# A change to a kernel

A Trainium2 kernel in raw Bass. Each change is traced through the code before it is run; then its result is given, and at the end why.

## The inputs

The reference program's inputs, by name, type and shape:

~~~text
L0_attn_hidden_states: float32 [16, 512, 256]
L0_attn_qkv_w: float32 [768, 256]
L0_attn_q_norm_w: float32 [256]
L0_attn_k_norm_w: float32 [256]
L0_attn_lr_proj_w: float32 [12, 256]
L0_attn_lr_proj_b: float32 [12]
L0_attn_w0: float32 [4, 128, 64]
L0_attn_w1: float32 [4, 64, 128]
L0_attn_w2: float32 [4, 128, 64]
L0_ffn_centroids: float32 [16, 256]
L0_ffn_expert_biases: float32 [16]
L0_ffn_Wr: float32 [16, 256, 256]
L0_ffn_br: float32 [16, 256]
L0_ffn_Ws: float32 [2, 256, 256]
L0_ffn_bs: float32 [2, 256]
L1_attn_gamma: float32 [256]
L1_attn_w_qkv: float32 [256, 3072]
L1_attn_w_out: float32 [1024, 256]
L1_ffn_weight: float32 [256, 256]
L1_ffn_alpha: float32 [1]
L1_ffn_bias: float32 [256]
~~~

## The kernel

This version passes the check below. Parts that the changes do not touch are left out, as marked.

~~~python
from contextlib import ExitStack
import concourse.bass as bass
from concourse import mybir
F32 = mybir.dt.float32
F32R = mybir.dt.float32r
ALU = mybir.AluOpType
ACT = mybir.ActivationFunctionType
AX = mybir.AxisListType
P = 128
D = 256
KD = D // P
NE = 16
NS = 2
FH, FD, FM = 4, 64, 128
H, DH = 16, 64
S = 512
TB = S // P
HP = H // 2
# ... lines 19 to 21 left out
class Step:
    def __init__(self, reg, scale, const):
        self.reg, self.scale, self.const = reg, scale, const
    def __add__(self, d):
        return Step(self.reg, self.scale, self.const + d)
    def slot(self, ring):
        assert self.reg is None or self.scale % ring == 0
        return self.const % ring
    def within(self, lo, hi):
        return True if self.reg is not None else lo <= self.const < hi
# ... lines 32 to 34 left out
def after(eng, sem, per, step, k):
    value = step.times(per, k)
    if step.reg is not None:
        assert step.scale * per + per * step.const + k > 0
        eng.wait_ge(sem, value)
    elif value > 0:
        eng.wait_ge(sem, value)
class Early:
    def __init__(self, nc, ctx):
# ... lines 44 to 47 left out
        self.wout = [w[:, n:n + m].rearrange("p (q n) -> p q n", q=HP) for w in self.halves]
        self.xT = [ctx.enter_context(nc.sbuf_tensor(f"xT_{p}", [P, KD, S], F32R)) for p in ("hi", "lo")]
        self.outs = ctx.enter_context(nc.sbuf_tensor("outs", [P, 2, S], F32))
        self.gamma1 = ctx.enter_context(nc.sbuf_tensor("gamma1", [P, KD], F32))
        self.xt_in, self.gamma_in, self.xh_act, self.xl_dve = [
            ctx.enter_context(nc.semaphore(n)) for n in ("xt_in", "gamma_in", "xh_act", "xl_dve")]
class Kept:
    def __init__(self, nc, ctx, tiles, jobs):
        def sb(name, shape, dt=F32):
            return ctx.enter_context(nc.sbuf_tensor(name, shape, dt))
# ... lines 58 to 66 left out
class Ahead:
    RING = 6
    def __init__(self, nc, ctx, io, part):
        self.acc = ctx.enter_context(nc.sbuf_tensor("acc_s", [P, self.RING, U, D], F32))
        self.x = ctx.enter_context(nc.sbuf_tensor("x_s", [P, self.RING, U, D], F32))
        self.a_in = [ctx.enter_context(nc.semaphore(f"a_in{i}_s")) for i in range(self.RING)]
# ... lines 73 to 98 left out
def need(eng, sem, per, n, k):
    if per * n + k > 0 and n >= 0:
        eng.wait_ge(sem, per * n + k)
def route(nc, io, rows, part, region, jobs, kept, ahead, wr, raw, bias_bc):
# ... lines 103 to 105 left out
    XR, XN, XT, RW = 3, 5, 8, 2
    spare = rows.shape[0] - NE * region
    with ExitStack() as ctx:
        def sb(name, shape, dt=F32):
            return ctx.enter_context(nc.sbuf_tensor(f"{name}_a", shape, dt))
        def sem(name):
            return ctx.enter_context(nc.semaphore(f"{name}_a"))
        def bank(name, n=1):
            return ctx.enter_context(nc.psum_tensor(f"{name}_a", [P, n, 512], F32))
# ... lines 115 to 128 left out
        before = sb("before", [P, P], F32R)
# ... lines 130 to 151 left out
        qn, acc = ahead.x[:, 0:2], ahead.x[:, 2:4]
# ... lines 153 to 173 left out
        small_in = [sem(f"small_in{i}") for i in range(7)]
        raw_in = [sem(f"raw_in{i}") for i in range(RW)]
        x_in = [sem(f"x_in{i}") for i in range(XR)]
        stored = [sem(f"stored{i}") for i in range(2)]
        sent = [sem(f"sent{i}") for i in range(XN)]
        (const_in, const_pool, const_dve, w1_act, wr_act, wr_dve, tern_dve, tern_pe, ln_dve, ln_pool, ln_act, t_pe,
         t_act, r_pe, r_act, r_dve, z_pool, zs_dve, zq_dve, q_pe, q_act, g_pe, g_act, g_dve, b_pe, b_act,
         rt_dve, rt_act, c_pe, tb_dve, ends_in) = map(sem, (
# ... lines 182 to 197 left out
        def _(sp):
# ... lines 199 to 221 left out
            for v in steps:
# ... lines 223 to 238 left out
                if 0 <= u < NU:
                    need(sp, b_act, 1, u, 1)
                    sp.dma_start(part[u], acc[:, u % 2]).then_inc(stored[u % 2], 16)
# ... lines 242 to 255 left out
        def _(g):
# ... lines 257 to 289 left out
            for v in steps:
                f2 = v + 2
                if 0 <= f2 < NU:
                    need(g, zs_dve, 1, f2, 1)
                    need(g, zq_dve, 3, f2 - 4, 1)
                    g.tensor_tensor(sums[:, f2 % 4, :, FH:FH + 1], sums[:, f2 % 4, :, FH:FH + 1], eps[:, 4:4 + U].unsqueeze(2),
                                    ALU.add).then_inc(z_pool, 1)
# ... lines 297 to 299 left out
                if v % 2 == 1 and 0 <= (v + 5) // 2 < GN:
# ... lines 301 to 303 left out
                    g.tensor_tensor(rstd[:, a % 2, 0], mv[:, a % 2, :, 1], eps[:, 0:TB], ALU.add).then_inc(ln_pool, 1)
# ... lines 305 to 308 left out
        def _(a):
# ... lines 310 to 317 left out
            for v in steps:
# ... lines 319 to 330 left out
                if 0 <= u < NU:
# ... lines 332 to 336 left out
                    a.activation(acc[:, u % 2].rearrange("p a b -> p (a b)"), psB[:, 0], ACT.Identity,
# ... lines 338 to 371 left out
        def _(v_):
# ... lines 373 to 378 left out
            def rest_of_weights():
                v.wait_ge(small_in[IN_S], 32)
                chain(v.tensor_tensor(wshare[:], raw_s[:, :, 0], raw_s[:, :, 1], ALU.add))
                chain(v.tensor_scalar(wshare[:], wshare[:], 1.0 / NS, None, ALU.mult))
                for k in range(KD):
                    chain(v.tensor_tensor(wshare[:, k, k * P:(k + 1) * P], wshare[:, k, k * P:(k + 1) * P], kept.ident[:], ALU.add))
                v.wait_ge(small_in[IN_B], 16 * NS * KD)
                chain(v.tensor_tensor(mean_b[:], raw_b[:, :, 0], raw_b[:, :, 1], ALU.add))
                chain(v.tensor_scalar(mean_b[:], mean_b[:], 1.0 / NS, None, ALU.mult))
            def ternary_delta():
                v.wait_ge(small_in[IN_T], 16)
                chain(v.tensor_reduce(delta[:, 0:1], raw_t[:].rearrange("p k n -> p (k n)"), AX.X, ALU.add, apply_absolute_value=True))
# ... lines 391 to 397 left out
            def hidden_product(u, p):
                c = 2 * u + p
                need(v, g_act, 1, c, 1)
                v.scalar_tensor_tensor(out=th[:, c % 8], in0=th[:, c % 8], scalar=1.0, in1=psG[:, :, 0:U * P],
                                       op0=ALU.add, op1=ALU.mult).then_inc(g_dve, 1)
# ... lines 403 to 414 left out
            def choose(q):
                s, r = small[:, q % 2], q % 2
                here = slice(q * TB, (q + 1) * TB)
                need(v, rt_act, 1, q, 1)
                route_op(q, 3, v.tensor_reduce(s[:, 1], expo[:, r], AX.X, ALU.add))
                route_op(q, 4, v.reciprocal(kept.share[0][:, here], s[:, 1]))
# ... lines 421 to 426 left out
            def choose_second(q):
                s, r = small[:, q % 2], q % 2
                here = slice(q * TB, (q + 1) * TB)
                route_op(q, 9, v.scalar_tensor_tensor(out=prob[:, r], in0=one[:, r, 0], scalar=-2.0, in1=prob[:, r],
                                                      op0=ALU.mult, op1=ALU.add))
# ... lines 432 to 436 left out
                route_op(q, 15, v.tensor_tensor(mask[:, r], one[:, r, 0], one[:, r, 1], ALU.add))
            def settle_places(q):
                r, here = q % 2, slice(q * TB, (q + 1) * TB)
                need(v, c_pe, 2, q, 1)
                route_op(q, 16, v.tensor_tensor(spot[:, r], psC[:, 0, 0:TB * NE].rearrange("p (t e) -> p t e", t=TB),
                                                in_tiles(ebase[:], TB), ALU.add))
                route_op(q, 17, v.tensor_tensor(one[:, r], one[:, r], spot[:, r].unsqueeze(1).to_broadcast([P, TOP, TB, NE]), ALU.mult))
                route_op(q, 18, v.tensor_reduce(kept.place_f[:, :, here], one[:, r], AX.X, ALU.add))
# ... lines 445 to 450 left out
            def make_tables():
                need(v, c_pe, 2, GN - 1, 2)
                tables(v.tensor_tensor(ends_u[:], psC[:, 0, 0:NE], ebase[:], ALU.add))
                tables(v.tensor_scalar(counts_i[:, 0:NE], psC[:, 0, 0:NE], float(P - 1), None, ALU.add))
                tables(v.tensor_scalar(counts_i[:, NE:2 * NE], counts_i[:, 0:NE], P.bit_length() - 1, None, ALU.arith_shift_right))
                tables(v.tensor_copy(tiles_f[:, 0], counts_i[:, NE:2 * NE]))
                tables(v.tensor_scalar(kept.step[:], tiles_f[:, 0], float(P), -float(region), ALU.mult, ALU.add))
                tables(v.tensor_tensor_scan(tiles_f[:, 1], masks[:, 2, 0:NE], tiles_f[:, 0], 0.0, ALU.mult, ALU.add))
# ... lines 459 to 462 left out
                v.tensor_reduce(jobs_f[:, 0], upto[:, 0], AX.X, ALU.add).then_inc(tb_dve, 1)
# ... lines 464 to 467 left out
                tables(v.tensor_reduce(jobs_f[:, 1], upto[:, 1], AX.X, ALU.add))
                tables(v.scalar_tensor_tensor(out=jobs_f[:, 2], in0=jobs_f[:, 0], scalar=float(region), in1=jcol[:, 2:4],
                                              op0=ALU.mult, op1=ALU.add))
                v.scalar_tensor_tensor(out=jobs_u[:, 1], in0=jobs_f[:, 1], scalar=-float(P), in1=jobs_f[:, 2],
                                       op0=ALU.mult, op1=ALU.add).then_inc(tb_dve, 1)
            def weights_low(c):
                if 0 <= c < 16:
                    at = weights_of_experts(c)
                    v.wait_ge(wr_act, c + 1)
# ... lines 477 to 483 stand in the diff
                    hidden_product(s, 0)
                if 0 <= f1 < NU:
                    need(v, z_pool, 2, f1, 2)
                    root = roots[:, f1 % 4]
                    v.scalar_tensor_tensor(out=qs[:, f1 % 4, 0], in0=root[:, :, FH:FH + 1].to_broadcast([P, U, FH]),
                                           scalar=1e-5, in1=root[:, :, 0:FH], op0=ALU.mult, op1=ALU.add).then_inc(zq_dve, 1)
                    need(v, zq_dve, 3, f1, 1)
                    v.reciprocal(qs[:, f1 % 4, 1], qs[:, f1 % 4, 0]).then_inc(zq_dve, 1)
                    need(v, zq_dve, 3, f1, 2)
                    need(v, q_pe, 1, f1 - 2, 1)
                    v.tensor_tensor(qn[:, f1 % 2].rearrange("p t (h d) -> p (t h) d", h=FH),
# ... lines 495 to 500 stand in the diff
                        v.wait_ge(const_in, 16 * 3)
                    at = f3 % GU * U
                    v.tensor_tensor(qw[:, f3 % 3], psR[:, :, 0:D], in_tiles(qw_bc[:], U), ALU.mult).then_inc(r_dve, 1)
                    v.tensor_tensor(score[:, f3 // GU % 2, at:at + U], psR[:, :, D:D + NE], in_tiles(ebias_bc[:], U),
                                    ALU.add).then_inc(r_dve, 1)
                if s % 2 == 1 and 0 <= (s + 5) // 2 < GN:
                    g = (s + 5) // 2
                    need(v, ln_pool, 2, g, 2)
                    v.scalar_tensor_tensor(out=rstd[:, g % 2, 2], in0=mv[:, g % 2, :, 0], scalar=-1.0, in1=rstd[:, g % 2, 1],
# ... lines 510 to 516 left out
                if 0 <= f3 < NU:
                    need(v, r_act, 3, f3, 3)
                    v.tensor_reduce(sums[:, f3 % 4, :, 0:FH], z2[:, f3 % 2].rearrange("p t (h d) -> p t h d", h=FH), AX.X,
                                    ALU.add).then_inc(zs_dve, 1)
# ... lines 521 to 548 left out
        def _(pe):
            pe.wait_ge(const_pool, POOL_CONST)
            def hidden(u, p):
# ... lines 552 to 557 left out
                for w, at in ((w0, 0), (w2, U * P)):
                    for j in range(2):
                        rows_j = slice(j * FD, (j + 1) * FD)
                        mm = pe.matmul(psG[:, j, at:at + U * P], w[rows_j, p],
                                       qt[rows_j, u % 2, p].rearrange("p a b -> p (a b)"), start=True, stop=True)
                mm.then_inc(g_pe, 1)
            for v in steps:
# ... lines 565 to 567 left out
                if 0 <= f4 < NU:
# ... lines 569 to 572 left out
                    for t in range(U):
                        for k in range(KD):
                            mm = pe.transpose(psT[:, 0, (t * KD + k) * P:(t * KD + k + 1) * P],
                                              xn[:, g % XN, at + t, k * P:(k + 1) * P], kept.ident[:])
                    mm.then_inc(t_pe, 1)
                if 0 <= f3 < NU:
# ... lines 579 to 583 left out
                    for t in range(U):
                        for k in range(KD):
                            mm = pe.matmul(psR[:, t, 0:D + NE], xt[:, f3 % XT, t, k], wq[:, k], start=(k == 0), stop=(k == KD - 1))
                    mm.then_inc(r_pe, 1)
                if v % 2 == 0 and 0 <= v // 2 < GN:
# ... lines 589 to 592 left out
                    for d in range(1, TB):
                        mm = pe.matmul(psC[:, 0, d * NE:TB * NE], every[:], picked[:, 0:(TB - d) * NE], start=False,
                                       stop=(d == TB - 1), skip_group_check=True)
                    mm.then_inc(c_pe, 1)
                if 0 <= v < NU:
                    hidden(v, 1)
                if 0 <= f1 < NU:
                    need(pe, zq_dve, 3, f1, 3)
                    need(pe, q_act, 1, f1 - 1, 1)
                    for p in range(FH // 2):
                        for t in range(U):
                            at = (p * U + t) * P
                            mm = pe.transpose(psQ[:, 0, at:at + P], qn[:, f1 % 2, t, p * P:(p + 1) * P], kept.ident[:])
                    mm.then_inc(q_pe, 1)
                if v % 2 == 0 and 0 <= v // 2 < GN:
# ... lines 608 to 611 left out
                    for d in range(1, TB):
                        mm = pe.matmul(psC[:, 0, 0:(TB - d) * NE], every[:], picked[:, d * NE:TB * NE], start=False,
                                       stop=(d == TB - 1), skip_group_check=True)
                    mm.then_inc(c_pe, 1)
                u = v - 1
                if 0 <= u < NU:
# ... lines 618 to 624 left out
                    rows_m = slice(m * P, (m + 1) * P)
# ... lines 626 to 629 left out
                    for j in range(2):
                        mm = pe.matmul(psB[j * FD:(j + 1) * FD, 0], w1[:, 2 * m + j], th[:, first:first + 3:2, j], start=False, stop=True,
                                       skip_group_check=True)
                    mm.then_inc(b_pe, 1)
# ... lines 634 to 636 left out
def experts(nc, io, rows, results, region, jobs, kept, ahead, second, wr, bias_bc):
    with ExitStack() as ctx:
        def sb(name, shape, dt=F32):
            return ctx.enter_context(nc.sbuf_tensor(f"{name}_e", shape, dt))
        def sem(name):
            return ctx.enter_context(nc.semaphore(f"{name}_e"))
        def bank(name, n=1):
            return ctx.enter_context(nc.psum_tensor(f"{name}_e", [P, n, 512], F32))
        XS = 12
# ... lines 646 to 651 left out
        psY = bank("psY", 3)
        x_in = [sem(f"x_in{i}") for i in range(XS)]
        y_out = [sem(f"y_out{i}") for i in range(4)]
        place_pool, t_pe, t_act, t_dve, y_pe, y_dve = map(sem, (
# ... lines 656 to 700 left out
        def _(g):
            g.tensor_copy(moved[:], kept.place_f[:]).then_inc(place_pool, 1)
            for e in range(1, NE):
# ... lines 704 to 706 left out
                g.tensor_tensor(moved[:], moved[:], shift[:], ALU.add).then_inc(place_pool, 1)
# ... lines 708 to 716 left out
        def _(v):
            weights = Offsets(mybir.EngineType.DVE, 0, (NE - 1) * D)
            for n in range(PAIRS + 1):
# ... lines 720 to 723 left out
                if m >= 0:
# ... lines 725 to 729 left out
                    for t in range(U):
                        v.tensor_tensor(ys[:, m % 4, t], psY[:, m % 3, t * D:(t + 1) * D], bias_bc[:, bass.ds(at[t], D)],
                                        ALU.add).then_inc(y_dve, 1)
        @block.tensor
        def _(pe):
            def turn(n):
                if n < PAIRS:
# ... lines 737 to 740 left out
                    for t in range(U):
                        j = n * U + t
                        for k in range(KD):
                            at = (t * KD + k) * P
                            mm = pe.transpose(psT[:, n % 2, at:at + P].bitcast(F32R), xs[:, j % XS, k * P:(k + 1) * P], kept.ident_r[:])
                    mm.then_inc(t_pe, 1)
# ... lines 747 to 749 left out
            for n in range(PAIRS):
# ... lines 751 to 754 left out
                for t in range(U):
# ... lines 756 to 758 left out
                    for k in range(KD):
# ... lines 760 to 763 left out
                        mm = pe.matmul(out, left[1], right[0], start=False, stop=(k == KD - 1))
                mm.then_inc(y_pe, 1)
def settle(nc, io, results, part, xT_dram, base_dram, early, kept, ahead, second, room):
    NU = part.shape[0]
    NW, W = NU // 2, 2 * U
    AR, YR, XR = ahead.RING, 6, 6
    LEAST = 1e-12 * float(D) ** -0.5
    with ExitStack() as ctx:
        def sb(name, shape, dt=F32):
            return ctx.enter_context(nc.sbuf_tensor(f"{name}_s", shape, dt))
        def sem(name):
            return ctx.enter_context(nc.semaphore(f"{name}_s"))
        def bank(name, n=1):
            return ctx.enter_context(nc.psum_tensor(f"{name}_s", [P, n, 512], F32))
        eps = sb("eps", [P, 2, W])
        acc, x, a_in = ahead.acc, ahead.x, ahead.a_in
# ... lines 780 to 793 left out
        y_in = [sem(f"y_in{i}") for i in range(YR)]
        stored = [sem(f"stored{i}") for i in range(2)]
        based = [sem(f"based{i}") for i in range(2)]
        (w_act, w_dve, gamma_dve, const_pool, s_dve, v_dve, f_dve, s_act, p_pe, x_act, t_pe, t_act, f_pe, o_dve) = map(sem, (
# ... lines 798 to 856 left out
        def _(a):
# ... lines 858 to 866 left out
            for w in range(NW + 1):
# ... lines 868 to 881 left out
                if w < NW:
                    need(a, v_dve, 1, w, 1)
# ... lines 884 to 892 left out
        def _(v):
# ... lines 894 to 897 left out
            v.tensor_scalar(early.gamma1[:], early.gamma1[:], 1.0, None, ALU.add).then_inc(gamma_dve, 1)
            v.wait_ge(gamma_dve, 1)
            def split_low(i):
                source, (hi, lo), k = second.pieces[i]
                v.wait_ge(w_act, i + 1)
                if k is None:
# ... lines 904 to 907 left out
            def finish(u):
                if 0 <= u < NU:
# ... lines 910 to 912 left out
                    for t in range(U):
                        v.scalar_tensor_tensor(out=base[:, u % 2, t], in0=psF[:, u % 2, t * D:(t + 1) * D], scalar=factor(u, GAIN, t),
                                               in1=x1[:, u % XR, t], op0=ALU.mult, op1=ALU.add).then_inc(o_dve, 1)
            def gathered(u):
# ... lines 917 to 922 left out
                for t in range(U):
                    n = u * U + t
                    v.scalar_tensor_tensor(out=acc[:, u % AR, t], in0=y[:, u % YR, t, 0], scalar=kept.share[0][:, n:n + 1],
                                           in1=psA[:, u % 4, t * D:(t + 1) * D], op0=ALU.mult, op1=ALU.add).then_inc(s_dve, 1)
                need(v, s_dve, SD, u, 2)
                need(v, o_dve, U, u - XR, U)
                for t in range(U):
                    n = u * U + t
                    v.scalar_tensor_tensor(out=x1[:, u % XR, t], in0=y[:, u % YR, t, 1], scalar=kept.share[1][:, n:n + 1],
                                           in1=acc[:, u % AR, t], op0=ALU.mult, op1=ALU.add).then_inc(s_dve, 1)
# ... lines 933 to 938 left out
            def variances(w):
                need(v, s_dve, SD, 2 * w + 1, SD)
                need(v, s_act, 1, w - 2, 1)
                v.tensor_tensor(vs[:, w % 2], mv[:, w % 2, :, 1].unsqueeze(1).to_broadcast([P, 2, W]), eps[:], ALU.add).then_inc(v_dve, 1)
            def factors(w):
                f, (inverse, other, s) = fac[:, w % 2], [newton[:, i] for i in range(3)]
                need(v, s_act, 1, w, 1)
                v.reciprocal(inverse, root[:, w % 2]).then_inc(f_dve, 1)
                need(v, f_dve, FC, w, 1)
                v.scalar_tensor_tensor(out=other, in0=vs[:, w % 2], scalar=0.5, in1=inverse, op0=ALU.mult, op1=ALU.mult).then_inc(f_dve, 1)
                need(v, f_dve, FC, w, 2)
                v.scalar_tensor_tensor(out=s, in0=root[:, w % 2], scalar=0.5, in1=other, op0=ALU.mult, op1=ALU.add).then_inc(f_dve, 1)
                need(v, f_dve, FC, w, 3)
                v.reciprocal(f[:, 0], s[:, 0]).then_inc(f_dve, 1)
# ... lines 953 to 957 left out
                v.reciprocal(f[:, SCALE], f[:, 2]).then_inc(f_dve, 1)
# ... lines 959 to 979 left out
        def _(pe):
            def parts(u):
                if u < NU:
                    pe.wait_ge(a_in[u % AR], 32 * (u // AR + 1))
                    need(pe, s_dve, SD, u - 4, 2)
                    for t in range(U):
                        pe.matmul(psA[:, u % 4, t * D:(t + 1) * D], kept.ident[:], x[:, u % AR, t], start=True, stop=False,
                                  skip_group_check=True)
                        for m in range(KD):
                            at = (t * KD + m) * P
                            mm = pe.matmul(psA[:, u % 4, at:at + P], acc[:, u % AR, m, t * P:(t + 1) * P], kept.ident[:], start=False,
                                           stop=True, skip_group_check=True)
                    mm.then_inc(p_pe, 1)
            def turn(u):
                need(pe, x_act, U, u, U)
                need(pe, t_act, 1, u - 2, 1)
                for t in range(U):
                    for k in range(KD):
                        at = (t * KD + k) * P
                        mm = pe.transpose(psT[:, u % 2, at:at + P], xr[:, u % 2, t, k * P:(k + 1) * P], kept.ident[:])
                mm.then_inc(t_pe, 1)
            def product(u):
                need(pe, t_act, 1, u, 1)
                need(pe, o_dve, U, u - 2, U)
                for t in range(U):
                    for k in range(KD):
                        out = psF[:, u % 2, t * D:(t + 1) * D]
                        mm = pe.matmul(out, xrt[:, u % 2, t, k], kept.wtern[:, k], start=(k == 0), stop=(k == KD - 1))
                mm.then_inc(f_pe, 1)
# ... lines 1009 to 1017 left out
def phase_b(nc, io, xT_dram, base_dram, early):
    B = base_dram.shape[0]
    NH = B * H
    NP = B * HP
    out_dram = io["out"].rearrange("(b t p) d -> b t p d", t=TB, p=P)
    with ExitStack() as ctx:
        def sb(name, shape, dt=F32):
            return ctx.enter_context(nc.sbuf_tensor(f"{name}_b", shape, dt))
        def sem(name):
            return ctx.enter_context(nc.semaphore(f"{name}_b"))
        inverse_dram = nc.dram_tensor("inverse_dram", [2, 2, S], F32, kind="Internal").ap()
        def bank(name, n=1):
            return ctx.enter_context(nc.psum_tensor(f"{name}_b", [P, n, 512], F32))
        wqkv, wout = early.wqkv, early.wout
        kA = sb("kA", [P, 4, S], F32R)
        qA = sb("qA", [P, 4, S], F32R)
        kB = sb("kB", [DH + TB, 4, S], F32R)
        qB = sb("qB", [DH + TB, 4, S], F32R)
        pf = sb("pf", [P, 2, 2, S])
        pp = [sb(f"pp_{p}", [P, 2, 2, S], F32R) for p in ("hi", "lo")]
        vals = [sb("vals_hi", [P, TB, H, DH + 1], F32R), sb("vals_lo", [P, TB, H, DH], F32R)]
        outs = early.outs
        inverse = sb("inverse", [P, 2, S])
        otf = sb("otf", [P, S])
        spread = sb("spread", [P, 2, 2, TB])
        ot = [sb(f"ot_{p}", [P, HP, S], F32R) for p in ("hi", "lo")]
        xT, xt_in = early.xT, early.xt_in
        acc = sb("acc", [P, TB, D])
        ident = sb("ident", [P, P], F32R)
        own_tile = sb("own_tile", [TB, TB])
# ... lines 1048 to 1063 stand in the diff
        base_in = [sem(f"base_in{t}") for t in range(TB)]
        out_st = [sem(f"out_st{t}") for t in range(TB)]
        READY = 5
        def flat(ap):
            return ap.rearrange("p a b -> p (a b)")
        def value_slots(part, t, half):
            return vals[part][:, t, half * HP:(half + 1) * HP, 0:DH]
        def value_heads(ap):
            return ap.rearrange("p (h d) -> p h d", h=HP)
        UNITS = {0: ("V", 0, 3), 1: ("O", -1, 2), 2: ("O", -1, 3), 3: ("V", 0, 4), 4: ("V", 0, 5),
                 5: ("V", 0, 6), 6: ("V", 0, 7), 7: ("O", -1, 4), 8: ("O", -1, 5), 9: ("O", -1, 6),
                 10: ("O", -1, 7), 11: ("O", 0, 0), 12: ("O", 0, 1), 13: ("V", 1, 0), 14: ("V", 1, 1),
                 15: ("V", 1, 2)}
        def batch(g, d=0):
            return Step(g.reg, 1, g.const // H + d)
        def pair_at(g, d):
            return Step(g.reg, HP, (g.const + d) // 2)
        def unit(g):
            kind, d, number = UNITS[g.const % H]
            b = batch(g, d)
            return (kind, b, number) if b.within(0, B) else None
        def former(g):
            for d in range(1, H):
# ... lines 1087 to 1092 stand in the diff
        def q_unit(g):
            p = pair_at(g, 2)
            return p if g.const % 2 == 0 and p.within(0, NP) else None
        block = ctx.enter_context(nc.Block())
        def for_steps(eng, step):
            for g in range(-3, H):
                step(Step(None, H, g))
            if B > 2:
                with eng.Fori(1, B - 1) as it:
                    for h in range(H):
                        step(Step(it, H, h))
            for g in range(H * (B - 1), NH + 11):
                step(Step(None, H, g))
        @block.sync
        def _(sp):
            def load_x(b):
                sp.dma_start(raw_x.bitcast(F32), xT_dram[b.times(1)]).then_inc(xt_in, 16)
            def load_base(b, t):
                after(sp, out_st[t], 16, b + -1, 16)
# ... lines 1112 to 1118 stand in the diff
                    sp.dma_start(spread[:, r, j], inverse[row:row + 1, r].rearrange("a (p t) -> a p t", p=P)[0:1])\
                        .then_inc(spread_in[j], 16)
            sp.dma_start(fbias_bc[:], io["fbias"].partition_broadcast(P)).then_inc(fb_in, 16)
            def step(g):
                p = q_unit(g)
                if p is not None:
                    two = slice(2 * p.slot(2), 2 * p.slot(2) + 2)
                    after(sp, kq_act, 4, p, 2)
                    sp.dma_start(kA[DH:2 * DH, two].bitcast(F32), kA[0:DH, two].bitcast(F32)).then_inc(dup_k, 16)
                if g.const % 2 == 0:
                    spread_sums(g)
                if p is not None:
                    after(sp, kq_act, 4, p, 4)
                    sp.dma_start(qB[0:DH, two].bitcast(F32), qA[0:DH, two].bitcast(F32)).then_inc(dup_q, 16)
                done = pair_at(g, -3)
                if g.const % H == 11 and g.within(0, NH) and batch(g, 1).within(0, B):
# ... lines 1135 to 1141 stand in the diff
                                     spread[:, r]).then_inc(inv_out, 16)
                        after(sp, inv_out, 16, done, 16)
                        for j in range(2):
                            sp.dma_start(inverse[j * DH:(j + 1) * DH, r],
                                         inverse_dram[r, j].partition_broadcast(DH)).then_inc(inv_in, 16)
                    spread_sums(g)
                def last_unit(g):
                    kind, b, number = unit(g) or ("", None, 0)
                    return (b, number - TB) if kind == "O" and number >= TB else (None, None)
                if g.reg is None and g.const == 0:
# ... lines 1152 to 1154 left out
                if b is not None:
                    after(sp, o_dve, 8, b, TB + t + 1)
                    sp.dma_start(out_dram[b.times(1), t], acc[:, t]).then_inc(out_st[t], 16)
                b, t = last_unit(g + -1)
                if b is not None and (b + 1).within(0, B):
                    load_base(b + 1, t)
            for_steps(sp, step)
            for t in range(TB):
                sp.wait_ge(out_st[t], 16 * B)
        @block.gpsimd
        def _(pool):
# ... lines 1166 to 1168 left out
            pool.memset(vals[0][:, :, :, DH:DH + 1].bitcast(F32), 1.0).then_inc(ready, 1)
# ... lines 1170 to 1173 left out
            def step(g):
                def low(c):
                    if c == 0:
                        after(pool, ph_act, 1, g, 1)
                    else:
                        after(pool, ph_dve, 1, g, 1)
                    pool.tensor_tensor(pp[1][:, c], pf[:, c], pp[0][:, c].bitcast(F32), ALU.subtract).then_inc(pl_pool, 1)
                p = pair_at(g, -5)
                if g.const % 2 == 1 and p.within(0, NP):
                    after(pool, ot_act, 1, p, 1)
                    pool.tensor_tensor(ot[1][:, p.slot(HP)], otf[:], ot[0][:, p.slot(HP)].bitcast(F32),
                                       ALU.subtract).then_inc(ot_pool, 1)
                if g.within(0, NH):
# ... lines 1187 to 1193 stand in the diff
                if g.within(0, NH):
                    low(1)
            for_steps(pool, step)
        @block.scalar
        def _(a):
            def rows_high(b, source):
                after(a, xt_in, 16, b, 16)
                a.activation(xT[0][:], source.bitcast(F32), ACT.Copy).then_inc(xh_act, 1)
            def step(g):
                def exp(c):
                    after(a, st_pe, 2, g, c + 1)
                    after(a, pl_pool, 2, g + -1, c + 1)
                    a.activation(pf[:, c], psS[:], ACT.Exp).then_inc(exp_act, 1)
                def high():
                    after(a, exp_act, 2, g, 1)
                    after(a, pv_pe, 2, g + -1, 1)
                    a.activation(pp[0][:, 0], pf[:, 0], ACT.Copy).then_inc(ph_act, 1)
                def values_high():
                    if unit(g) is not None and unit(g)[0] == "V":
                        kind, b, number = unit(g)
                        half, t = number // TB, number % TB
                        after(a, v_pe, 8, b, number + 1)
                        after(a, pv_pe, 2, Step(b.reg, H, (b.const - 1) * H + half * 8 + 7), 2)
                        if number == 0 and b.reg is None and b.const == 0:
                            a.wait_ge(ready, READY)
                        a.activation(value_slots(0, t, half), value_heads(psY[:, 0]), ACT.Copy).then_inc(v_act, 1)
                here, p = g.within(0, NH), q_unit(g)
                def part(dst, j, scale):
                    a.activation(dst[0:DH, 2 * p.slot(2) + j], psX[j * DH:(j + 1) * DH, 0], ACT.Copy,
                                 scale=scale).then_inc(kq_act, 1)
                if p is not None:
                    after(a, kq_pe, 2, p, 1)
                    after(a, st_pe, 2, g + -1, 2)
# ... lines 1227 to 1233 left out
                if m.within(0, NH):
                    q, r, j = pair_at(m, 0), pair_at(m, 0).slot(2), m.const % 2
                    mine, other = slice(j * DH, (j + 1) * DH), slice((1 - j) * DH, (1 - j) * DH + 1)
                    values, total = slice(0, DH), slice(DH, DH + 1)
                    after(a, pv_pe, 2, m, 2)
                    after(a, nm_pool, 1, q + -2, 1)
                    a.activation(inverse[other, r], psV[total, m.slot(2)], ACT.Copy).then_inc(nm_act, 1)
                    a.activation(outs[mine, r], psV[values, m.slot(2)], ACT.Copy).then_inc(nm_act, 1)
                if p is not None:
                    after(a, kq_pe, 2, p, 2)
                    part(qA, 0, DH ** -0.5)
                    part(qA, 1, DH ** -0.5)
                done = pair_at(g, -4)
                if g.const % 2 == 0 and done.within(0, NP):
                    after(a, nm_pool, 1, done, 1)
                    if done.slot(HP) < HP // 2:
                        after(a, o_pe, 8, batch(g + -4, -1), TB)
                    else:
                        after(a, o_pe, 8, batch(g + -4), 1)
                        if done.slot(HP) >= HP - KD and batch(g).within(0, B):
                            after(a, xl_dve, KD, batch(g), KD)
                    a.activation(ot[0][:, done.slot(HP)], otf[:], ACT.Copy).then_inc(ot_act, 1)
                values_high()
                if g.const % H == 12 and g.within(0, NH) and batch(g, 1).within(0, B):
                    after(a, kq_pe, 2, pair_at(g, 2), 2)
                    rows_high(batch(g, 1), raw_x)
            for_steps(a, step)
# ... lines 1261 to 1266 stand in the diff
            def step(g):
                p = q_unit(g)
                def low(dst, hi, j, k, scale):
                    slot = 2 * p.slot(2) + j
                    after(v, kq_act, 4, p, k)
                    v.scalar_tensor_tensor(out=dst(slot), in0=psX[j * DH:(j + 1) * DH, 0], scalar=scale,
                                           in1=hi[0:DH, slot].bitcast(F32), op0=ALU.mult,
                                           op1=ALU.subtract).then_inc(kq_dve, 1)
                if p is not None:
                    for j in range(2):
                        low(lambda slot: kB[0:DH, slot], kA, j, j + 1, 1.0)
                n = g + 1
                def maximum(c):
                    after(v, sn_pe, 2, n, c + 1)
                    v.tensor_reduce(negmax[:, n.slot(2), 2 * c:2 * c + 2], psN[:], AX.X, ALU.max,
                                    negate=True).then_inc(mx_dve, 1)
                if n.within(0, NH):
                    maximum(0)
                t = g.const % H - 3
                if 0 <= t < TB and batch(g, -1).within(0, B):
                    b = batch(g, -1)
                    if b.reg is None and b.const == 0:
                        v.wait_ge(fb_in, 16)
                    after(v, o_dve, 8, b, t + 1)
                    v.tensor_tensor(acc[:, t], acc[:, t], fbias_bc[:], ALU.add).then_inc(fb_dve, 1)
                if g.const % H == 13 and g.within(0, NH) and batch(g, 1).within(0, B):
                    rows_low(batch(g, 1), raw_x, 1)
                if n.within(0, NH):
                    maximum(1)
                if g.within(0, NH):
                    after(v, exp_act, 2, g, 2)
                    after(v, pv_pe, 2, g + -1, 2)
                    v.tensor_copy(pp[0][:, 1], pf[:, 1]).then_inc(ph_dve, 1)
                def row():
                    if n.within(0, NH):
                        after(v, mt_pe, 1, n, 1)
                        v.tensor_tensor(qB[DH:DH + TB, n.slot(4)].rearrange("r (t p) -> r t p", t=TB),
                                        psN[0:TB, 0, 0:P].unsqueeze(1).to_broadcast([TB, TB, P]),
                                        own_tile[:].unsqueeze(2).to_broadcast([TB, TB, P]), ALU.mult).then_inc(mr_dve, 1)
                def q_low(j):
                    if p is not None:
                        low(lambda slot: qA[DH:2 * DH, slot], qA, j, j + 3, DH ** -0.5)
                q_low(0)
                if g.const % 2 == 0:
                    row()
                q_low(1)
                if unit(g) is not None:
                    kind, b, number = unit(g)
                    half, t = number // TB, number % TB
                    if kind == "V":
                        after(v, v_act, 8, b, number + 1)
                        v.tensor_tensor(value_slots(1, t, half), value_heads(psY[:, 0]),
# ... lines 1319 to 1324 stand in the diff
                            after(v, fb_dve, TB, b, t + 1)
                        v.tensor_tensor(acc[:, t], psY[:, 0, 0:D], acc[:, t], ALU.add).then_inc(o_dve, 1)
                if g.const % 2 == 1:
                    row()
# ... lines 1329 to 1335 stand in the diff
                    v.reciprocal(spread[:, r], spread[:, r]).then_inc(nm_dve, 1)
            v.wait_ge(ready, READY)
            v.tensor_copy(ident[:], otf[:, 0:P]).then_inc(const_dve, 1)
            for_steps(v, step)
        @block.tensor
        def _(pe):
            def three(out, left, right, start, stop):
                (lh, ll), (rh, rl) = left, right
                pe.matmul(out, lh, rh, start=start, stop=False)
                pe.matmul(out, lh, rl, start=False, stop=False)
                return pe.matmul(out, ll, rh, start=False, stop=stop)
# ... lines 1347 to 1350 left out
            def kq(g, p, which):
                if p is None:
                    return
                first = (1 if which == 0 else 0) * H * DH + p.slot(HP) * P
                b = Step(p.reg, 1, p.const // HP)
                if which == 0:
                    after(pe, xl_dve, KD, b, KD)
                    after(pe, kq_dve, 4, p + -1, 4)
                else:
                    after(pe, kq_dve, 4, p, 2)
                for k in range(KD):
                    cols = slice(first, first + P)
                    mm = three(psX[:, 0], (wqkv[0][:, k, cols], wqkv[1][:, k, cols]),
                               (xT[0][:, k], xT[1][:, k]), k == 0, k == KD - 1)
                mm.then_inc(kq_pe, 1)
            def scores(n, c):
                s = n.slot(4)
                if c == 0:
                    p = pair_at(n, 0)
                    after(pe, dup_k, 16, p, 16)
                    after(pe, kq_dve, 4, p, 4)
                    after(pe, mr_dve, 1, n + -1, 1)
                else:
                    after(pe, mx_dve, 2, n, 1)
                for t in range(2):
                    i = 2 * c + t
                    mm = pe.matmul(psN[:, t], qA[:, s, i * P:(i + 1) * P], kA[:, s], start=True, stop=True)
                mm.then_inc(sn_pe, 1)
            def scores_t(g, c):
                s = g.slot(4)
                if c == 0:
                    after(pe, mr_dve, 1, g, 1)
                    after(pe, dup_q, 16, pair_at(g, 0), 16)
                    after(pe, exp_act, 2, g + -1, 2)
                else:
                    after(pe, exp_act, 2, g, 1)
                for t in range(2):
                    keys = slice((2 * c + t) * P, (2 * c + t + 1) * P)
                    pe.matmul(psS[:, t], kA[:, s, keys], qA[:, s], start=True, stop=False)
                    mm = pe.matmul(psS[:, t], kB[:, s, keys], qB[:, s], start=False, stop=True)
                mm.then_inc(st_pe, 1)
            def weigh(g, c):
                h, b = g.const % H, batch(g)
                after(pe, ph_dve if c else ph_act, 1, g, 1)
                after(pe, v_dve, 8, b, TB * (h // 8) + 2 * c + 2)
                if c == 0:
                    after(pe, nm_act, 2, g + -2, 2)
                for t in range(2):
                    i = 2 * c + t
                    pe.matmul(psV[0:DH + 1, g.slot(2)], values(0, h, i), pp[0][:, c, t], start=(i == 0), stop=False)
                    pe.matmul(psV[0:DH, g.slot(2)], values(1, h, i), pp[0][:, c, t], start=False, stop=False)
                after(pe, pl_pool, 2, g, c + 1)
                for t in range(2):
                    i = 2 * c + t
# ... lines 1405 to 1411 stand in the diff
                        k, fb, n = former(g)
                        after(pe, v_dve if k == "V" else o_dve, 8, fb, n + 1)
                    rows = slice(t * P, (t + 1) * P)
                    if kind == "V":
                        after(pe, xl_dve, KD, b, KD)
                        cols = slice(2 * H * DH + half * S, 2 * H * DH + (half + 1) * S)
                        for k in range(KD):
                            mm = three(psY[:, 0], (xT[0][:, k, rows], xT[1][:, k, rows]),
                                       (wqkv[0][:, k, cols], wqkv[1][:, k, cols]), k == 0, k == KD - 1)
                        mm.then_inc(v_pe, 1)
                    else:
                        after(pe, ot_pool, 1, Step(b.reg, HP, b.const * HP + 4 * half + 3), 1)
                        for q in range(4 * half, 4 * half + 4):
                            mm = three(psY[:, 0, 0:D], (ot[0][:, q, rows], ot[1][:, q, rows]),
                                       (wout[0][:, q], wout[1][:, q]), q == 4 * half, q == 4 * half + 3)
                        mm.then_inc(o_pe, 1)
            def step(g):
                here, n, m = g.within(0, NH), g + 1, g + -1
                first = g.reg is None and g.const == -3
# ... lines 1431 to 1434 left out
                if n.within(0, NH):
                    scores(n, 0)
                if m.within(0, NH):
# ... lines 1438 to 1440 left out
                if n.within(0, NH):
# ... lines 1442 to 1445 left out
                    shared(g)
                if here:
                    weigh(g, 0)
                if n.within(0, NH):
                    if n.reg is None and n.const == 0:
                        pe.wait_ge(const_dve, 2)
                    after(pe, mx_dve, 2, n, 2)
                    pe.matmul(psN[0:TB, 0, 0:P], negmax[:, n.slot(2)], ident[:], start=True, stop=True).then_inc(mt_pe, 1)
                if g.const % 2 == 0:
                    shared(g)
# ... lines 1456 to 1461 stand in the diff
    region = N + P
    jobs = 2 * ((TOP * N + NE * (P - 1)) // P // 2 + 1)
    spare = jobs - TOP * N // P
    rows = nc.dram_tensor("rows_dram", [NE * region + spare * P, D], F32, kind="Internal").ap()
    results = nc.dram_tensor("results_dram", [jobs * P, D], F32, kind="Internal").ap()
    part = nc.dram_tensor("part_dram", [N // P // U, P, U, D], F32, kind="Internal").ap()
    xT = nc.dram_tensor("xT_dram", [B, P, KD, S], F32, kind="Internal").ap()
    base = nc.dram_tensor("base_dram", [B, P, TB, D], F32, kind="Internal").ap()
    with ExitStack() as ctx:
        early = Early(nc, ctx)
# ... lines 1472 to 1518 left out
~~~

## The check

Each version is built for the chip and then run in the instruction-level simulator with its race detector on. The run must end, and the outputs must be finite and agree with the reference within bounds. A version can fail by a data race, a semaphore race, a deadlock, NaN or inf, wrong values, a read of memory that it has not written, or a refusal by the build. The simulator fills memory that was never written with NaN and refuses most reads of bytes that still belong to an earlier tile.

## Change 1, to the kernel above

~~~diff
--- before.py
+++ after.py
@@ -477,7 +477,6 @@
                     v.tensor_tensor(wr[1][at], raw[:, c % RW], wr[0][at].bitcast(F32), ALU.subtract).then_inc(wr_dve, 1)
             for s in steps:
                 f1, f3, f4 = s + 1, s + 3, s + 4
-                weights_low(s - 3)
                 if s == NU - 1:
                     make_tables()
                 if 0 <= s < NU:
@@ -495,6 +494,7 @@
                                     qw[:, f1 % 3].rearrange("p t (h d) -> p (t h) d", h=FH),
                                     qs[:, f1 % 4, 1].rearrange("p t h -> p (t h)").unsqueeze(2).to_broadcast([P, U * FH, FD]),
                                     ALU.mult).then_inc(zq_dve, 1)
+                weights_low(s - 3)
                 if 0 <= f3 < NU:
                     need(v, r_act, 3, f3, 2)
                     if f3 == 0:
@@ -1048,16 +1048,17 @@
         raw_x = ot[0][:, HP - KD:HP]
         fbias_bc = sb("fbias_bc", [P, D])
         negmax = sb("negmax", [P, 2, TB], F32R)
+        ones = sb("ones", [P, P])
         psN = bank("psN", 2)
         psS = bank("psS", 2)
         psV = bank("psV", 2)
         psX = bank("psX")
         psY = bank("psY")
         (ready, const_dve, kq_pe, kq_act, kq_dve, dup_k, dup_q, sn_pe, mx_dve, mt_pe, mr_dve,
-         st_pe, exp_act, ph_act, ph_dve, pl_pool, pv_pe, nm_act, nm_dve, nm_pool, inv_out, inv_in, ot_act, ot_pool, v_pe, v_act, v_dve, o_pe, o_dve) = map(sem, (
+         st_pe, exp_act, ph_act, ph_dve, pl_pool, pv_pe, nm_act, nm_dve, nm_pool, inv_out, inv_in, ot_act, ot_pool, one_dve, all_pe, all_dve, v_pe, v_act, v_dve, o_pe, o_dve) = map(sem, (
              "ready", "const_dve", "kq_pe", "kq_act", "kq_dve", "dup_k", "dup_q", "sn_pe",
              "mx_dve", "mt_pe", "mr_dve", "st_pe", "exp_act", "ph_act", "ph_dve", "pl_pool", "pv_pe", "nm_act", "nm_dve", "nm_pool", "inv_out", "inv_in", "ot_act",
-             "ot_pool", "v_pe", "v_act", "v_dve", "o_pe", "o_dve"))
+             "ot_pool", "one_dve", "all_pe", "all_dve", "v_pe", "v_act", "v_dve", "o_pe", "o_dve"))
         fb_in, fb_dve = map(sem, ("fb_in", "fb_dve"))
         xh_act, xl_dve = early.xh_act, early.xl_dve
         spread_in = [sem(f"spread_in{j}") for j in range(2)]
@@ -1087,6 +1088,12 @@
                 if unit(g + -d) is not None:
                     return unit(g + -d)
             return None
+        def is_last(p):
+            return p.reg is None and p.const == NP - 1
+        def ends(g):
+            return unit(g) is not None and unit(g)[0] == "O" and unit(g)[1].reg is None and unit(g)[1].const == B - 1 and unit(g)[2] >= TB
+        def last_sums(t):
+            return (psS[:, 0], psS[:, 1], psX[:, 0], psY[:, 0])[t][:, 0:D]
         def k_unit(g):
             p = pair_at(g, 3)
             return p if g.const % 2 == 1 and p.within(0, NP) else None
@@ -1112,7 +1119,7 @@
                 sp.dma_start(acc[:, t], base_dram[b.times(1), :, t, :]).then_inc(base_in[t], 16)
             def spread_sums(g):
                 m = g + -1
-                if m.within(0, NH):
+                if m.within(0, NH) and not is_last(pair_at(m, 0)):
                     j, pair = m.const % 2, pair_at(m, 0)
                     row, r = (1 - j) * DH, pair.slot(2)
                     after(sp, nm_act, 4, pair, 2 * j + 1)
@@ -1135,7 +1142,7 @@
                     after(sp, o_pe, 8, batch(g, -1), 8)
                     load_x(batch(g, 1))
                 if g.const % 2 == 1:
-                    if done.within(0, NP):
+                    if done.within(0, NP) and not is_last(done):
                         r = done.slot(2)
                         after(sp, nm_dve, 1, done, 1)
                         sp.dma_start(inverse_dram[r].rearrange("j (p t) -> p j t", p=P),
@@ -1187,7 +1194,10 @@
                     low(0)
                 p = pair_at(g, -4)
                 if g.const % 2 == 0 and p.within(0, NP):
-                    after(pool, inv_in, 32, p, 32)
+                    if is_last(p):
+                        pool.wait_ge(all_dve, 2)
+                    else:
+                        after(pool, inv_in, 32, p, 32)
                     after(pool, nm_act, 4, p, 4)
                     after(pool, ot_pool, 1, p + -1, 1)
                     pool.tensor_tensor(otf[:], outs[:, p.slot(2)], inverse[:, p.slot(2)], ALU.mult).then_inc(nm_pool, 1)
@@ -1261,6 +1271,7 @@
         @block.vector
         def _(v):
             v.memset(kB[DH:DH + TB].bitcast(F32), 1.0).then_inc(const_dve, 1)
+            v.memset(ones[:], 1.0).then_inc(one_dve, 1)
             def rows_low(b, source, k):
                 after(v, xh_act, 1, b, 1)
                 v.tensor_tensor(xT[1][:, k], source[:, k].bitcast(F32), xT[0][:, k].bitcast(F32), ALU.subtract).then_inc(xl_dve, 1)
@@ -1319,6 +1330,9 @@
                                         value_slots(0, t, half).bitcast(F32), ALU.subtract).then_inc(v_dve, 1)
                     else:
                         after(v, o_pe, 8, b, number + 1)
+                        if ends(g):
+                            v.tensor_tensor(acc[:, t], last_sums(t), acc[:, t], ALU.add).then_inc(o_dve, 1)
+                            return
                         if half == 0:
                             after(v, base_in[t], 16, b, 16)
                         else:
@@ -1329,7 +1343,11 @@
                 if g.const % H == 12 and g.within(0, NH) and batch(g, 1).within(0, B):
                     rows_low(batch(g, 1), raw_x, 0)
                 done = pair_at(g, -3)
-                if g.const % 2 == 1 and done.within(0, NP):
+                if g.const % 2 == 1 and done.within(0, NP) and is_last(done):
+                    v.wait_ge(all_pe, 1)
+                    for j in range(2):
+                        v.reciprocal(inverse[j * DH:(j + 1) * DH, done.slot(2)], psN[j * DH:(j + 1) * DH, j]).then_inc(all_dve, 1)
+                elif g.const % 2 == 1 and done.within(0, NP):
                     for j in range(2):
                         after(v, spread_in[j], 16, done, 16)
                     r = done.slot(2)
@@ -1405,7 +1423,7 @@
                     mm = pe.matmul(psV[0:DH + 1, g.slot(2)], values(0, h, i), pp[1][:, c, t], start=False, stop=(i == TB - 1))
                 mm.then_inc(pv_pe, 1)
             def shared(g):
-                if unit(g) is not None:
+                if unit(g) is not None and not ends(g):
                     kind, b, number = unit(g)
                     half, t = number // TB, number % TB
                     if former(g) is not None:
@@ -1456,6 +1474,26 @@
                 elif not first:
                     kq(g, k_unit(g), 0)
             for_steps(pe, step)
+            r, tiles = (NP - 1) % 2, [slice(t * P, (t + 1) * P) for t in range(TB)]
+            pe.wait_ge(one_dve, 1)
+            pe.wait_ge(nm_act, 4 * NP - 1)
+            pe.wait_ge(mr_dve, NH)
+            for j in range(2):
+                row = (1 - j) * DH
+                mm = pe.matmul(psN[:, j], ones[row:row + 1], inverse[row:row + 1, r], start=True, stop=True)
+            mm.then_inc(all_pe, 1)
+            pe.wait_ge(exp_act, 2 * NH)
+            pe.wait_ge(kq_act, 4 * NP)
+            pe.wait_ge(kq_dve, 4 * NP)
+            pe.wait_ge(o_dve, 8 * (B - 1) + TB)
+            pe.wait_ge(ot_pool, NP - 1)
+            for t in range(TB):
+                for k in range(HP // 2, HP - 1):
+                    three(last_sums(t), (ot[0][:, k, tiles[t]], ot[1][:, k, tiles[t]]), (wout[0][:, k], wout[1][:, k]), k == HP // 2, False)
+            pe.wait_ge(ot_pool, NP)
+            for t in range(TB):
+                three(last_sums(t), (ot[0][:, HP - 1, tiles[t]], ot[1][:, HP - 1, tiles[t]]), (wout[0][:, HP - 1], wout[1][:, HP - 1]),
+                      False, True).then_inc(o_pe, 1)
 def two_layers(nc, **io):
     N = io["x"].shape[0]
     B = N // S
~~~

### Trace

1. The diff, in order.
 - `weights_low(s - 3)` moves, in the DVE loop of `route`, from the head of a step to after the `qn` product.
 - `ones` [P, P] fp32 is added (512 bytes per partition), with semaphores `one_dve`, `all_pe`, `all_dve`.
 - Helpers `is_last`, `ends`, `last_sums` are added. The last names banks psS 0, psS 1, psX, psY, columns 0:D.
 - SP skips `spread_sums` and the DRAM round trip of `inverse` for the last pair.
 - Pool waits `all_dve` 2 instead of `inv_in` for that pair.
 - DVE memsets `ones`, adds `last_sums(t)` to `acc[:, t]` in an early branch with `return`, and takes reciprocals from psN.
 - PE skips `shared` for `ends`, and gets a tail after `for_steps`.

2. `weights_low` moved. For s=3 it handles c=0: it waits `wr_act` 1, then writes `wr[1]` and increments `wr_dve`. It still runs once for each c, in order, and its wait travels with it. Could the waits now in front of it (`z_pool`, `q_pe` f1-2, `g_act`) depend on `wr_dve` of the same c? Raw is a ring of 2, so the refill for c+2 waits on it. The ACT and SP lines for that are left out, so this cannot be closed in full. Nothing printed shows a cycle.

3. Which steps are special? NH = 16B and NP = 8B. `ends(g)` needs kind "O", b = B-1 and number 4..7, which are entries 7..10 with d = -1, so g = NH+7..NH+10. `for_steps` runs to NH+10, so all four are reached. The same numbers of an earlier batch have b < B-1, or a register, and keep the old path. `done = pair_at(g, -3)` equals NP-1 at odd g = NH+1. Pool's `pair_at(g, -4)` equals NP-1 at g = NH+2. `return` at NH+7 and later skips the `row`, `rows_low` and `done` work, all of which is out of range there.

4. Does DVE's `v.wait_ge(all_pe, 1)` at NH+1 deadlock against a PE still inside `for_steps`? At NH+1 the DVE unit is O number 2, handled before the `done` block, so `o_dve` reaches 8(B-1)+3 first. PE at NH+2 has O number 3, and its `former` wait asks for exactly 8(B-1)+3, which is met. Entries 3..6 are V of batch B, so they give None. Entries 7..10 are skipped. PE thus reaches the tail without DVE's later steps. DVE then consumes O number 3 at NH+2, giving `o_dve` 8(B-1)+4 = 8(B-1)+TB, the value the tail asks for after the ones product. No cycle.

5. The ones product. `nm_act` order per pair is inverse j=0, outs, inverse j=1, outs, so 4·NP-1 covers both rows. For j=0, row = 64; for j=1, row = 0. Operands are `ones[row:row+1]` [1,128] and `inverse[row:row+1, r]` [1,512], both fp32 and both starting at the same partition. The output is psN[:, j], one full bank. psN's earlier readers are the maxima and `row()`. `mr_dve` NH is the last of them, one per n from 0 to NH-1. `ones` is covered by `one_dve`. No unwritten bytes are read here.

6. Reciprocals: `inverse[j*DH:(j+1)*DH, slot]` from `psN[j*DH:..., j]`, with equal start partitions and a single PSUM input. They overwrite rows 0 and 64, which PE has read. PE matmuls complete in order per the Trainium skill's TensorE page, so `all_pe` on the second covers both. Pool's older read of that slot (pair NP-3) is ordered by ACT's `after(a, nm_pool, 1, q + -2, 1)`, then `nm_act`, PE and `all_pe`. Pool waits `all_dve` 2, the full total, and `nm_act` 4·NP. That closes.

7. Banks of `last_sums`. psS: `exp_act` 2·NH covers its readers. psX: `kq_act` 4·NP and `kq_dve` 4·NP, four each per pair. psY: `o_dve` 8(B-1)+TB, with V readers earlier on the chain. The first loop takes slots 4..6, pairs NP-4..NP-2, with `ot_pool` NP-1. Slot 7 follows `ot_pool` NP, which Pool gives at g = NH+3. Each bank has its own start (k == 4) and continues without one, so bits of different banks do not interfere. The four `o_pe` increments reach 8(B-1)+5..8, matching `after(v, o_pe, 8, b, number + 1)`. Each DVE read is of a bank PE has finished.

8. The other operand of the new add is `acc[:, t]`. Who wrote it last? At g = NH+3+t, DVE runs `v.tensor_tensor(acc[:, t], acc[:, t], fbias_bc[:], ALU.add).then_inc(fb_dve, 1)`. For t=0 that is NH+3, and the new add reads `acc[:, 0]` at NH+7. The old path for half 1 held `after(v, fb_dve, TB, b, t + 1)`. The new branch issues its add and returns before that wait.

9. Is the order given some other way? Take t=3: the fbias add is at NH+6, with t=0,1,2 of the new adds at NH+7..9, and the read at NH+10. DVE waits in that stretch are only `o_pe` 8(B-1)+5..8. `o_pe` comes from PE, whose tail waits are `one_dve`, `nm_act`, `mr_dve`, `exp_act`, `kq_act`, `kq_dve`, `o_dve` 8(B-1)+4 and `ot_pool`. The newest DVE event among them is O number 3 at NH+2, or `all_dve` at NH+1 through Pool. All precede NH+3. DVE's own waits at NH+3..6 are on `o_dve` 8(B-1)+t+1, again no later than NH+2. So no semaphore path runs from any `fb_dve` increment to the read and write of `acc[:, t]`.

10. Does the shared queue close it? The Trainium skill's VectorE page says the DRAIN does not make a same-engine read-after-write safe. It reports that one intervening op hid the stale read in measurement, and three stand between here. That is a timing observation, not a semaphore order. The surrounding code also waits on DVE's own semaphores for such pairs: `after(v, o_dve, 8, b, t + 1)` before the fbias add, and `need(v, zq_dve, 3, f1, 1)`. The removed wait was of that sort.

11. Remaining places. SP's output DMA waits `o_dve` 8b+TB+t+1 and is followed by the final `out_st` waits, so the store is ordered after the new add. The skipped `spread_in`, `nm_dve`, `inv_out` and `inv_in` counts belong to the last pair, and no later wait asks for them.

12. Weighing. Values would likely come out right, and the schedule ends. The unresolved part is the hidden raw ring of step 2, with no sign of trouble. The certain defect is the unordered pair on `acc[:, t]`: the fbias add's write against the last add's read and write, present on every schedule. The forecast is that the race detector reports it as a data race in SBUF.

Verdict before the run: it fails with a data race (chance of passing: 10 in 100).

### Result

The version failed with a data race.

~~~text
RaceCondition: Single-core race (core 0)
READ(acc_b) without proper synchronization with prior op WRITE(acc_b) which is DVE instruction #3545, but this READ is only synchronized with DVE instructions through #3544.
Prior Instruction I-17305 : DVE TensorTensor wait:S[o_dve_b]>=121 out=[dt.float32@acc_b_set:[[1024, 128], [1, 256]]] in=[dt.float32@acc_b_set:[[1024, 128], [1, 256]], dt.float32@fbias_bc_b_set:[[256, 128], [1, 256]]] op=AluOpType.add  update:S[fb_dve_b]++1
Current Instruction I-17313 : DVE TensorTensor wait:S[o_pe_b]>=125 out=[dt.float32@acc_b_set:[[1024, 128], [1, 256]]] in=[dt.float32@psS_b_set:[[1024, 128], [1, 256]], dt.float32@acc_b_set:[[1024, 128], [1, 256]]] op=AluOpType.add  update:S[o_dve_b]++1
~~~

## Trying a fix

Steps 8 and 9 found this. The wait `o_dve_b` >= 121 is the prior `fbias_bc` add, 8·15+1, so B = 16 and t = 0. The wait `o_pe_b` >= 125 is the new add, 8·15+5. It lacks `fb_dve` >= 61, which the `ends` branch must supply for each t.

~~~diff
--- before.py
+++ after.py
@@ -1332,4 +1332,5 @@
                         after(v, o_pe, 8, b, number + 1)
                         if ends(g):
+                            after(v, fb_dve, TB, b, t + 1)
                             v.tensor_tensor(acc[:, t], last_sums(t), acc[:, t], ALU.add).then_inc(o_dve, 1)
                             return
~~~

Each last add now waits for `fb_dve` 61 to 64, the completion of the bias add on its own `acc[:, t]`, before it reads and writes. Those increments are issued at NH+3 to NH+6, ahead of the waits in the same queue, and need only `o_dve` values up to 124, so no cycle arises. No space or count changes. The remaining risk is a fault that the race hid, in the tail's banks or in the moved `weights_low`, whose surroundings are partly left out. Chance of passing: 89 in 100.

The patched version passed the check.

The run confirms that the order on `acc[:, t]` was all that this check still missed; the patched version was not run on a chip. The patch cures the fault with the wait that the other add of the second half already makes. It gives up no part of the change, and the code shows no other place to mend. The moved `weights_low` and the tail's banks passed only together, so neither is proven alone.

## Why change 1 failed

Before the change, `after(v, fb_dve, TB, b, t + 1)` ordered the add of the second half behind the bias add. The rule comes from the message: queue order on DVE does not synchronise a read with an earlier write there. The Trainium skill's VectorE page agrees for the DRAIN. Chip harm is unclear: that page measured that one intervening DVE op removes the stale read, and three intervene here, but it promises nothing.

The trace in hindsight. The forecast was right that a data race on `acc[:, t]` would be reported. Steps 8 and 9 decided it, and both hold.

Step 10's "removed wait" is a wait still printed but bypassed by the new branch.

Step 2 rested on left-out ACT and SP lines. The patched version keeps the moved `weights_low`, the new banks and the PE tail, and passed, which settles those doubts for this check. The trace named no second fault, and none showed.

To carry over. When a new branch bypasses waits of the old path, list each of them for every operand that the branch still reads or writes, including waits on the engine's own semaphore. Then check that the branch makes each such wait itself, or that an earlier wait or an explicit drain in its queue or a chain through another engine already gives the order.
